# A change to a kernel

A Trainium2 kernel in raw Bass. Each change is traced through the code before it is run; then its result is given, and at the end why.

## The inputs

From the reference program:

~~~python
kernel_name = 'mk_prb_d2_jaxref_r8_4bf721'
~~~

The reference program's inputs, by name, type and shape:

~~~text
L0_attn_x: float32 [2, 1024, 512]
L0_attn_Wqkv: float32 [512, 384]
L0_attn_bqkv: float32 [384]
L0_attn_Wo: float32 [128, 512]
L0_attn_bo: float32 [512]
L0_ffn_W_res: float32 [16, 512]
L0_ffn_W_pre: float32 [4, 512]
L0_ffn_W_post: float32 [4, 512]
L0_ffn_H_res_base: float32 [4, 4]
L0_ffn_H_pre_base: float32 [4]
L0_ffn_H_post_base: float32 [4]
L0_ffn_gate: float32 [1]
L0_ffn_W_branch: float32 [128, 128]
L1_attn_Wq: float32 [4096, 512]
L1_attn_Wk_down: float32 [256, 512]
L1_attn_Wv_down: float32 [256, 512]
L1_attn_Wk_up: float32 [1024, 256]
L1_attn_Wv_up: float32 [1024, 256]
L1_attn_Wo: float32 [512, 4096]
L1_ffn_weight: float32 [512, 512]
L1_ffn_lora_A: float32 [8, 512, 16]
L1_ffn_lora_B: float32 [8, 16, 512]
L1_ffn_gw1: float32 [32, 512]
L1_ffn_gb1: float32 [32]
L1_ffn_ln_gamma: float32 [32]
L1_ffn_ln_beta: float32 [32]
L1_ffn_gw2: float32 [8, 32]
L1_ffn_gb2: float32 [8]
~~~

## The kernel

This version passes the check below. Parts that the changes do not touch are left out, as marked.

~~~python
from contextlib import ExitStack
import numpy as np
import concourse.bass as bass
from concourse import mybir
F32 = mybir.dt.float32
F32R = mybir.dt.float32r
BF16 = mybir.dt.bfloat16
ALU = mybir.AluOpType
ACT = mybir.ActivationFunctionType
AX = mybir.AxisListType
P = 128
B, S, HID = 2, 1024, 512
N = B * S
NT = N // P
TB = S // P
CH = HID // P
D = 128
LN_EPS = 1e-5
RMS_EPS = 1.1920929e-07
NS = 4
NZ = NS * NS
NLOG = NZ + 2 * NS
# ... lines 23 to 28 stand in the diff
LATW = KV_HEADS * LAT
LC = LATW // P
KVW = KV_HEADS * D
EXP, TOPK, RANK = 8, 2, 16
GH = 4 * EXP
# ... lines 34 to 36 left out
SCALE = float(D) ** -0.5
MASKED = -1e30
class Shared:
    def __init__(self, nc):
        self.nc, self.own, self.cleared = nc, [], []
    def semaphore(self, name):
        self.own.append(self.nc.alloc_semaphore(name))
        return self.own[-1]
    def end_stage(self):
        while self.cleared:
            self.nc.release_semaphore(self.cleared.pop())
# ... lines 48 to 51 left out
XT, WQ, WO, REST, KEPT = 34, 66, 82, 98, 204
def placed(nc, name, kb, shape, dt=F32):
    return nc.alloc_sbuf_tensor_at(name, shape, dt, offset=BASE + int(kb * 1024))
class Column:
    def __init__(self, nc, kb, end):
        self.nc, self.at, self.end = nc, kb, end
    def __call__(self, name, shape, dt=F32):
        kb = self.at
        bytes_ = (2 if dt == BF16 else 4) * int(np.prod(shape[1:]))
        self.at += -(-bytes_ // 32) * 32 / 1024
        assert self.at <= self.end, (name, self.at, self.end)
        return placed(self.nc, name, kb, shape, dt)
def mm3(pe, out, terms, start=True, stop=True):
    n = len(terms)
    for i, (wh, wl, xh, xl) in enumerate(terms):
        pe.matmul(out, wh, xh, start=start and i == 0, stop=False)
        pe.matmul(out, wh, xl, start=False, stop=False)
        last = pe.matmul(out, wl, xh, start=False, stop=stop and i == n - 1)
# ... lines 70 to 72 left out
def split_weights(pool, m, w_hi, w, k, n, ok):
    pool.tensor_tensor(w[:, 0, k, :], f32(w[:, 1, k, :]), m.zero[:].to_broadcast([P, w.shape[3]]), ALU.add).then_inc(w_hi, 1)
    pool.wait_ge(w_hi, n)
    pool.tensor_tensor(w[:, 1, k, :], f32(w[:, 1, k, :]), f32(w[:, 0, k, :]), ALU.subtract).then_inc(ok, 1)
def layer0_project(nc, a, m, bank):
    with ExitStack() as ctx:
        def sem(name):
            return m.semaphore(name)
# ... lines 81 to 85 left out
        logs = Column(nc, 190, 194)
        wlogT_h, wlogT_l = logs("wlogT_h", [P, CH, P], F32R), logs("wlogT_l", [P, CH, P], F32R)
        sb = Column(nc, 196, 207.8)
# ... lines 89 to 99 left out
        xn, x1 = m.xn0, m.acc
# ... lines 101 to 126 left out
        def _(pool):
# ... lines 128 to 135 left out
            pool.tensor_tensor(wqkv2_l[:], wqkv, f32(wqkv2_h[:]), ALU.subtract).then_inc(wq_lo, 1)
            def rms_of(n):
                cols = slice(TQ * n, TQ * n + TQ)
                pool.wait_ge(ssq_ok, TQ * (n + 1))
                pool.tensor_scalar(tmpv[:, 1, cols], ssq[:, cols], 1.0 / HID, RMS_EPS, ALU.mult,
                                   ALU.add).then_inc(rms_in, 1)
                pool.wait_ge(rms_in, n + 1)
                pool.tensor_tensor(rms[:, cols], tmpv[:, 1, cols], mhalf[:, cols], ALU.pow).then_inc(rms_ok, 1)
            for n in range(4):
                cols = slice(TQ * n, TQ * n + TQ)
                pool.wait_ge(mv_done, TQ * (n + 1))
                pool.tensor_scalar(tmpv[:, 0, cols], mv[:, cols, 1], 1.0, LN_EPS, ALU.mult,
                                   ALU.add).then_inc(var_eps, 1)
# ... lines 149 to 158 left out
        def _(dve):
            def stats(n):
                dve.wait_ge(x_in[n], 16)
                for t in range(TQ * n, TQ * n + TQ):
                    dve.bn_stats(st[:, t, :], x1[:, t, :]).then_inc(st_done, 1)
# ... lines 164 to 166 left out
            def norm(n):
# ... lines 168 to 170 left out
                for t in range(TQ * n, TQ * n + TQ):
                    if t == TQ * n:
                        dve.wait_ge(mv_done, TQ * n + TQ)
                    dve.tensor_scalar(xn[:, t, :], x1[:, t, :], mv[:, t, 0:1], rstd[:, t:t + 1], ALU.subtract,
                                      ALU.mult).then_inc(xn_ok, 1)
            def low_xT(n):
                for t in range(TQ * n, TQ * n + TQ):
                    dve.wait_ge(xT_hi, t + 1)
                    cols = slice(t * P, t * P + P)
                    dve.tensor_tensor(xT0_l[:, :, cols], bank[t % 2][:].rearrange("p (c t) -> p c t", c=CH),
                                      f32(xT0_h[:, :, cols]), ALU.subtract).then_inc(xT_lo, 1)
            def post(n):
                dve.wait_ge(rms_ok, n + 1)
                dve.wait_ge(lg_mm, n + 1)
                for k in range(TQ):
                    t = TQ * n + k
                    dve.scalar_tensor_tensor(out=m.logits[:, t, :], in0=bank[7][:, k * NLOG:(k + 1) * NLOG],
                                             scalar=rms[:, t:t + 1], in1=zbase, op0=ALU.mult,
                                             op1=ALU.add).then_inc(lg_ok, 1)
# ... lines 190 to 192 left out
            dve.tensor_tensor(wlogT_l[:], wlog[:], f32(wlogT_h[:]), ALU.subtract).then_inc(wl_lo, 1)
# ... lines 194 to 202 left out
        def _(act):
# ... lines 204 to 209 left out
            def high_xT(n):
# ... lines 211 to 214 left out
                for t in range(TQ * n, TQ * n + TQ):
# ... lines 216 to 218 left out
                    act.activation(junk[:], xn[:, t, :], ACT.Square, accum_out=ssq[:, t:t + 1]).then_inc(ssq_ok, 1)
# ... lines 220 to 244 left out
        def _(pe):
            pe.wait_ge(const, 5)
            def turn_x(n):
                for t in range(TQ * n, TQ * n + TQ):
# ... lines 249 to 251 left out
                    for c in range(CH):
                        last = pe.transpose(bank[t % 2][:, c * P:(c + 1) * P], xn[:, t, c * P:(c + 1) * P], m.ident[:])
                    last.then_inc(xT_mm, 1)
# ... lines 255 to 267 left out
            def post(n):
# ... lines 269 to 271 left out
                for k in range(TQ):
                    last = pe.transpose(bank[6][:, k * D:k * D + D], vT[:, k * P:k * P + P], m.ident[:])
                last.then_inc(v_mm, 1)
# ... lines 275 to 277 left out
                for k in range(TQ):
                    last = pe.transpose(bank[7][:, k * NLOG:(k + 1) * NLOG], lgT[:, k * P:k * P + P],
                                        m.ident[0:NLOG, 0:NLOG])
                last.then_inc(lg_mm, 1)
# ... lines 282 to 287 left out
                    post(s - 2)
def layer0_mix(nc, a, m, bank, bank2):
# ... lines 290 to 304 stand in the diff
        turned = Column(nc, 162, 178)
        pT, oT = turned("pT0", [P, PT_SLOTS, 512]), turned("oT0", [P, 512])
        wbr, wo0 = turned("wbr", [P, D]), turned("wo0", [P, HID])
        nmax, rsum, rinv = sb("nmax0", [P, NT, 2]), sb("rsum0", [P, NT]), sb("rinv0", [P, NT])
        shares = probs[:].rearrange("p a b c -> p (a b c)").rearrange("p (t n c) -> p t n c", t=NT, n=NS)
        xn, x1 = m.xn0, m.acc
        w_in, gate_ok, later = sem("b_w_in"), sem("b_gate"), sem("b_later")
        chain, chain_act = sem("b_chain"), sem("b_chainact")
# ... lines 313 to 318 stand in the diff
        RW_STEPS, HEAD_STEPS = 5, 11
        TURNS, WEIGHS = ((0, 1, 2), (3, 4), (5, 6), (7,)), ((0,), (1, 2), (3, 4), (5, 6, 7))
        rows = lambda x: x[:]
        cols = lambda x: x[:].rearrange("p t i j -> p t j i")
# ... lines 323 to 336 stand in the diff
        def _(sp):
            sp.dma_start(wbr[:], a["w_branch"]).then_inc(w_in, 16)
            sp.dma_start(wo0[:], a["w_out0"]).then_inc(w_in, 16)
            sp.dma_start(gate[:, 0:1], a["gate"]).then_inc(w_in, 16)
# ... lines 341 to 343 left out
            sp.dma_start(m.xn_s, xn[:, TB:NT, :]).then_inc(later, 16)
            sp.wait_ge(y_ok, 4)
            sp.dma_start(m.y_s, y[:, TB:NT, :]).then_inc(later, 16)
            sp.wait_ge(later, 32)
        @block.gpsimd
        def _(pool):
            pool.wait_ge(chain, RW_STEPS)
            for t in range(NT):
                pool.tensor_tensor(shares[:, t, :, :], xn[:, t, :].rearrange("p (n c) -> p n c", n=NS),
                                   rw[:, t, 0, :].unsqueeze(2).to_broadcast([P, NS, D]), ALU.mult).then_inc(xp_ok, 1)
            for part, count in enumerate(CHUNKS):
                pool.wait_ge(k_ok, part + 1)
                have = 2 * CHUNKS[0] * part + part + 1
                with pool.Fori(0, count) as it:
                    for half in range(2):
                        for k in range(PARTS):
# ... lines 360 to 365 stand in the diff
            def after(ins):
                done[0] += 1
                ins.then_inc(chain, 1)
                dve.wait_ge(chain, done[0])
# ... lines 370 to 372 left out
            pq = m.logits[:, :, NZ:NLOG].rearrange("p t (k n) -> p t k n", k=2)
            wide = lambda x: x[:].unsqueeze(3).to_broadcast([P, NT, 2, NS])
            after(dve.tensor_reduce(rwm[:], pq, AX.X, ALU.max))
            after(dve.tensor_tensor(rw[:], pq, wide(rwm), ALU.subtract))
# ... lines 377 to 385 left out
            after(dve.tensor_reduce(u[:], rows(Z), AX.X, ALU.max))
            after(dve.tensor_tensor(T[:], Z[:], over_rows(u), ALU.subtract))
            assert done[0] == HEAD_STEPS
            after_act()
            after(dve.tensor_reduce(sm[:], rows(T), AX.X, ALU.add))
            after_act()
            after(dve.tensor_tensor(u[:], u[:], lrow[:], ALU.add))
            after(dve.tensor_tensor(Z[:], Z[:], over_rows(u), ALU.subtract))
            after(dve.tensor_reduce(v[:], cols(Z), AX.X, ALU.max))
            after(dve.tensor_tensor(T[:], Z[:], over_cols(v), ALU.subtract))
            after_act()
# ... lines 397 to 403 stand in the diff
                dve.wait_ge(smax, 2 * t + 1)
                dve.tensor_scalar(nmax[:, t, 1:2], nmax[:, t, 0:1], SCALE, None, ALU.mult).then_inc(smax, 1)
            def invert(t):
                dve.wait_ge(p_exp, t + 1)
                dve.reciprocal(rinv[:, t:t + 1], rsum[:, t:t + 1]).then_inc(p_inv, 1)
            def add_heads(t):
                dve.wait_ge(wo_mm, t + 1)
                dve.wait_ge(p_inv, t + 1)
                dve.scalar_tensor_tensor(out=x1[:, t, :], in0=bank[7 - t % 2][:], scalar=rinv[:, t:t + 1], in1=x1[:, t, :],
                                         op0=ALU.mult, op1=ALU.add).then_inc(x1_ok, 1)
            between = {}
            for t in range(NT):
# ... lines 416 to 429 stand in the diff
                    for k in range(PARTS):
                        by = turned_part(part_of(T, k)) if half % 2 else part_of(T, k)
                        dve.wait_ge(scaled[k], half + 1)
                        dve.tensor_reduce(part_of(sm, k), by, AX.X, ALU.add).then_inc(summed[k], 1)
                        dve.wait_ge(summed[k], half + 1)
                        dve.reciprocal(part_of(col if half % 2 else row, k), part_of(sm, k)).then_inc(factor_ok[k], 1)
                    for step, t in between.pop(half, ()):
                        step(t)
                for k in range(PARTS):
# ... lines 439 to 466 stand in the diff
                act.wait_ge(chain, at)
                act.activation(out, in_, func).then_inc(chain_act, 1)
            chain_step(2, rw[:], rw[:], ACT.Exp)
            act.wait_ge(w_in, 48)
            act.activation(gate[:, 1:2], gate[:, 0:1], ACT.Exp, scale=-1.0).then_inc(gate_ok, 1)
            at = HEAD_STEPS
            chain_step(at, T[:], T[:], ACT.Exp)
            at += 1
            chain_step(at, lrow[:], sm[:], ACT.Ln)
# ... lines 476 to 482 stand in the diff
                act.activation(quarter, bank[6][:], ACT.Copy).then_inc(xpT_ok, 1)
                act.wait_ge(y_mm, n + 1)
# ... lines 485 to 494 stand in the diff
                        for j in TURNS[qt]:
                            n = TB * (unit - 1) + j
# ... lines 497 to 500 left out
                    if unit < UNITS:
                        t = UQ * unit + qt
                        act.wait_ge(smax, 2 * t + 2)
                        act.activation(probs[:, unit % 2, qt, :], bank2[2 + 2 * (t % 2)], ACT.Exp, bias=nmax[:, t, 1:2],
                                       scale=SCALE, accum_out=rsum[:, t:t + 1]).then_inc(p_exp, 1)
                        if t == 8:
                            logs()
                if unit:
                    act.wait_ge(pv_mm, TB * unit)
                    act.activation(oT[:], bank[6][:], ACT.Copy).then_inc(o_ok, 1)
            act.wait_ge(m.ffn_in, 16 * 5)
            for high, low in m.right[0]:
                act.activation(high[:], f32(low[:]), ACT.Copy).then_inc(m.ffn_hi, 1)
        @block.tensor
        def _(pe):
            for n in range(4):
# ... lines 517 to 519 left out
                for k in range(4):
                    for j in range(NS):
                        last = pe.matmul(bank[6][:, k * P:(k + 1) * P], shares[:, 4 * n + k, j, :], m.ident[:], start=j == 0, stop=j == NS - 1)
                last.then_inc(xp_mm, 1)
                pe.wait_ge(xpT_ok, n + 1)
                if n:
                    pe.wait_ge(y_ok, n)
                for k in range(4):
                    last = pe.matmul(bank[7][:, k * P:(k + 1) * P], y[:, 4 * n + k, :], wbr[:], start=True, stop=True)
                last.then_inc(y_mm, 1)
            for unit in range(UNITS + 1):
                b, bp = unit * UQ // TB, (unit - 1) * UQ // TB
                for qt in range(UQ):
                    if unit < UNITS:
# ... lines 534 to 536 left out
                        for half in range(2):
                            ks = slice(b * S + 512 * half, b * S + 512 * half + 512)
                            last = pe.matmul(bank[2 + 2 * (t % 2) + half][:], m.q0[:, t * P:t * P + P], m.k0[:, ks], start=True, stop=True)
                        last.then_inc(s_mm, 1)
                    if unit:
# ... lines 542 to 548 left out
                        if qt == 0:
                            pe.wait_ge(p_exp, UQ * unit)
                            turn(0)
                            turn(1)
                        for j in WEIGHS[qt]:
                            n = TB * (unit - 1) + j
                            pe.wait_ge(t_ok, n + 1)
                            if j == 0 and unit > 1:
                                pe.wait_ge(x1_ok, UQ * (unit - 1))
# ... lines 558 to 561 left out
                if unit:
                    pe.wait_ge(o_ok, unit)
                    for t in range(UQ * unit - UQ, UQ * unit):
                        if t >= 2:
                            pe.wait_ge(x1_ok, t - 1)
                        qs = slice(t % UQ * P, t % UQ * P + P)
                        pe.matmul(bank[7 - t % 2][:], oT[:, qs], wo0[:], start=True, stop=True).then_inc(wo_mm, 1)
def layer1_inputs(nc, a, m, bank, b):
    with ExitStack() as ctx:
        def sem(name):
            return m.semaphore(f"c{b}_{name}")
        def at(name, kb, shape, dt=F32):
# ... lines 574 to 576 left out
        x1 = m.acc[:, TB * b:TB * b + TB, :]
# ... lines 578 to 582 left out
        SLOTS = 4
        xn, st_kv = at("xn1", 162, [P, TB, HID]), at("kv_out", 162, [P, SLOTS, 2, 512], F32R)
# ... lines 585 to 587 left out
        col = Column(nc, 194, KEPT)
        sb = lambda name, shape, dt=F32: col(f"{name}{b}", shape, dt)
# ... lines 590 to 605 left out
        st_done, mv_done, var_eps, rstd_ok, xn_ok = sem("st"), sem("mv"), sem("var"), sem("rstd"), sem("xn")
# ... lines 607 to 609 left out
        chain, hvar, hrstd, diff, ediff, cnt_mm = (sem(n) for n in ("chain", "hvar", "hrstd", "diff", "ediff", "cnt"))
# ... lines 611 to 624 left out
        def _(sp):
# ... lines 626 to 642 left out
            for w, (kind, i, n) in enumerate(ups):
                sp.wait_ge(kv_lo, w + 1)
                if kind == "k":
                    sp.dma_start(m.k_s[b * KV_HEADS + n, :, :, i * 512:i * 512 + 512], f32(st_kv[:, w % SLOTS])).then_inc(stored[w % SLOTS], 16)
# ... lines 647 to 668 left out
        def _(pool):
# ... lines 670 to 673 left out
            def split_low(high, low):
                pool.tensor_tensor(low, f32(low), f32(high), ALU.subtract).then_inc(w_lo, 1)
# ... lines 676 to 710 left out
        def _(dve):
# ... lines 712 to 734 left out
            def low_latent(d):
                dve.wait_ge(dn_hi, d + 1)
                for high, low, src in latent_parts(d, bank[DOWN_BANKS[d % 3]]):
                    last = dve.tensor_tensor(low, src, f32(high), ALU.subtract)
# ... lines 739 to 744 left out
            def after(ins):
                nonlocal steps
                steps += 1
                ins.then_inc(chain, 1)
                dve.wait_ge(chain, steps)
# ... lines 750 to 831 left out
            if final:
# ... lines 833 to 839 left out
                for n in range(2 * HALVES):
# ... lines 841 to 852 left out
                    dve.tensor_tensor(m.tw[:], src, bank[0][:], ALU.mult).then_inc(tw_ok, 1)
                    dve.wait_ge(tw_hi, n + 1)
                    dve.tensor_tensor(m.tw_l[:], m.tw[:], f32(m.tw_h[:]), ALU.subtract).then_inc(tw_lo, 1)
                    for t in range(TQ * n, TQ * n + TQ):
# ... lines 857 to 859 left out
                        dve.tensor_tensor(m.acc[:, t, :], m.acc[:, t, :], bank[MAIN_BANKS[t % 2]][:], ALU.add).then_inc(lora_ok, 1)
        @block.scalar
        def _(act):
# ... lines 863 to 873 left out
            def high_latent(d):
                act.wait_ge(dn_mm, d + 1)
                for high, _, src in latent_parts(d, bank[DOWN_BANKS[d % 3]]):
                    last = act.activation(high, src, ACT.Copy)
                last.then_inc(dn_hi, 1)
# ... lines 879 to 889 left out
            for w in range(len(ups)):
# ... lines 891 to 895 left out
                if w == GATE_EXP:
                    act.wait_ge(diff, 1)
                    act.activation(tg[:, 1, :], best[:], ACT.Exp).then_inc(ediff, 1)
# ... lines 899 to 905 left out
        def _(pe):
            def turn_x(t):
# ... lines 908 to 910 left out
                for c in range(CH):
                    last = pe.transpose(bank[t % 2][:, c * P:(c + 1) * P], xn[:, t, c * P:(c + 1) * P], m.ident[:])
                last.then_inc(xT_mm, 1)
# ... lines 914 to 936 left out
            def turn_h(n):
# ... lines 938 to 940 left out
                for k in range(TQ):
                    last = pe.transpose(bank[7][:, k * GH:(k + 1) * GH], hT[:, k * P:(k + 1) * P], m.ident[0:GH, 0:GH])
                last.then_inc(ht_mm, 1)
# ... lines 944 to 997 left out
            if final:
                pe.wait_ge(diff, 2)
                pe.matmul(bank[4][:, 0:TOPK * EXP], m.ones[:], m.counts[:, 0], start=True, stop=True).then_inc(cnt_mm, 1)
                for n in range(2 * HALVES):
# ... lines 1002 to 1006 left out
                    for k in range(TQ):
                        last = pe.transpose(bank[0][:, k * P:(k + 1) * P], m.wexp[:, k, :, :].rearrange("p e r -> p (e r)"), m.ident[:])
                    last.then_inc(wx_mm, 1)
# ... lines 1010 to 1018 left out
def layer1_attention(nc, a, m, bank, bank2, out, b):
    with ExitStack() as ctx:
# ... lines 1021 to 1026 stand in the diff
        xT = m.xT[b]
        wq, wo, wq_in, wq_ok, wo_in = m.wq[b], m.wo[b], m.wq_in[b], m.wq_ok[b], m.wo_in[b]
        keys = sb("keys", [P, 2, S], F32R)
        vals = sb("vals", [P, 2, TB, D], F32R)
        q = sb("q", [P, 2, REP, S], F32R)
        probs = [sb("probs_even", [P, REP, S]), sb("probs_odd", [P, REP, S - P])]
        causal = sb("causal", [P, S], BF16)
        PT_SLOTS = 3
        pT = sb("pT", [P, PT_SLOTS, 2, REP * P], F32R)
        oT = sb("oT", [P, 2, 2, REP * P], F32R)
        free = sb("free", [P, 4])
        nmax, rsum, rinv = (sb(n, [P, TB, REP]) for n in ("nmax", "rsum", "rinv"))
# ... lines 1039 to 1041 left out
        s_mm, s_max, p_exp, p_inv, p_ok, p_last = (sem("e_" + n) for n in ("s_mm", "s_max", "p_exp", "p_inv", "p_ok", "p_last"))
        t_mm, t_hi, t_lo, pv_mm = (sem("e_" + n) for n in ("t_mm", "t_hi", "t_lo", "pv_mm"))
        o_hi, o_lo, w_mm, x_add = (sem("e_" + n) for n in ("o_hi", "o_lo", "w_mm", "x_add"))
        stored, causal_ok, s_seen = sem("e_stored"), sem("e_causal"), sem("e_s_seen")
        mixes_later = b < B - 1
# ... lines 1047 to 1053 stand in the diff
        T0, PV0, O0, X0 = 2, PT_SLOTS, 1, 1
        def first_tile(u):
            return sum(TB - k for k in range(u))
# ... lines 1057 to 1071 left out
        def steps(last):
            order, due = [], []
            def emit(*step):
                if step[0] == "turn" and step[2] == 0:
                    ours = [d for d in due if d[1][0] in ("probs", "norm") and d[1][1] == step[1]]
# ... lines 1077 to 1172 left out
        def _(sp):
            def load(dst, src):
                return sp.dma_start(f32(dst), src)
            def keys_of(g, k):
                return m.k_s[b * KV_HEADS + g, :, k, :]
            def vals_of(g, k, half):
                return m.v_s[b, :, k, 4 * half:4 * half + 4, g, :]
            def later_loads(t):
                if t:
                    sp.wait_ge(mixed, 2 * (NS + 1) * t)
                sp.dma_start(later_x[:], m.xn_s[:, t, :]).then_inc(later_in, 16)
                sp.dma_start(later_y[:], m.y_s[:, t, :]).then_inc(later_in, 16)
            def loads(it, g):
                sp.wait_ge(q_mm, it * QS + QS)
                load(wq[:, 1], m.wq_s[g]).then_inc(wq_in, 16)
                sp.wait_ge(pv_mm, it * TILES + (PV0 + first_tile(4)))
                for k in range(2):
                    load(vals[:, k, 4:8, :], vals_of(g, k, 1)).then_inc(v_in[1], 16)
                sp.wait_ge(s_mm, it * SC + SC)
                for k in (1, 0):
                    load(keys[:, k, :], keys_of(g, k)).then_inc(k_in, 16)
                sp.wait_ge(pv_mm, it * TILES + (PV0 + TILES))
                for k in range(2):
                    load(vals[:, k, 0:4, :], vals_of(g, k, 0)).then_inc(v_in[0], 16)
                sp.wait_ge(w_mm, it * TB + TB)
                load(wo[:, 1], m.wo_s[g]).then_inc(wo_in, 16)
            for k in range(2):
                load(keys[:, k, :], keys_of(0, k)).then_inc(k_in, 16)
            for half in (1, 0):
                for k in range(2):
                    load(vals[:, k, 4 * half:4 * half + 4, :], vals_of(0, k, half)).then_inc(v_in[half], 16)
            if b == B - 1:
                sp.dma_start(out[0].rearrange("(t p) c -> p t c", p=P), m.acc[:, 0:TB, :]).then_inc(stored, 16)
            if mixes_later:
# ... lines 1207 to 1214 stand in the diff
                if b == B - 1:
                    sp.dma_start(out[b, i * P:i * P + P, :], m.acc[:, TB * b + i, :]).then_inc(stored, 16)
# ... lines 1217 to 1219 left out
        def _(pool):
# ... lines 1221 to 1228 left out
            def mixing(t):
                x = m.acc[:, TB * (b + 1) + t, :].rearrange("p (i c) -> p i c", i=NS)
                pool.wait_ge(later_in, 32 * (t + 1))
                for j in range(NS + 1):
                    n = 2 * ((NS + 1) * t + j)
                    stream = later_x[:, j * D:(j + 1) * D] if j < NS else later_y[:]
                    weight = m.mix[:, TB * (b + 1) + t, :, j] if j < NS else m.rw[:, TB * (b + 1) + t, 1, :]
                    if n:
# ... lines 1237 to 1243 stand in the diff
            def body(it, last, beside=iter(())):
                for kind, *arg in steps(last):
                    if kind == "wo parts":
                        pool.wait_ge(wo_in, it * 16 + 16)
                        split_weights(pool, m, m.w_hi[b], wo, arg[0], it * (CH + REP) + (CH + arg[0] + 1), wo_ok)
                    if kind == "wq parts":
                        pool.wait_ge(wq_in, it * 16 + 32)
                        split_weights(pool, m, m.w_hi[b], wq, arg[0], it * (CH + REP) + (CH + REP + arg[0] + 1), wq_ok)
                    if kind == "norm" and arg[1] < REP - 1:
                        u, h = arg
# ... lines 1254 to 1267 stand in the diff
                body(ITERS - 1, True)
        @block.vector
        def _(dve):
            def query_low(k, n, first=False):
                h, cols = q_place(k)
# ... lines 1273 to 1279 stand in the diff
                        h = arg[1]
                        off, n, _ = columns(u)
                        dve.wait_ge(s_mm, it * SC + (REP * u + h + 1))
                        dve.sem_inc(s_seen, 1)
                        row = bank2[2 * (h % 2)][:, off:off + n]
                        dve.tensor_tensor_reduce(out=row, in0=row, in1=causal[:, S - n:S], scale=-1.0, scalar=-2 * MASKED, op0=ALU.add,
                                                 op1=ALU.min, accum_out=nmax[:, u, h:h + 1]).then_inc(s_max, 1)
                    elif kind == "norm":
# ... lines 1288 to 1293 stand in the diff
                            dve.tensor_scalar(p, p, rinv[:, u, h:h + 1], None, ALU.mult).then_inc(p_last, 1)
                    elif kind == "turn":
                        n = first_tile(u) + arg[1]
                        dve.wait_ge(t_hi, it * TILES + (n + 1))
                        dve.tensor_tensor(pT[:, n % PT_SLOTS, 1, :], bank[T_BANK + n % 2], f32(pT[:, n % PT_SLOTS, 0, :]),
                                          ALU.subtract).then_inc(t_lo, 1)
                    elif kind == "heads":
                        dve.wait_ge(o_hi, it * TB + (u + 1))
                        dve.tensor_tensor(oT[:, u % 2, 1, :], bank[O_BANK], f32(oT[:, u % 2, 0, :]), ALU.subtract).then_inc(o_lo, 1)
                    elif kind == "add":
                        x = m.acc[:, TB * b + TB - 1 - u, :]
                        dve.wait_ge(w_mm, it * TB + (u + 1))
                        dve.tensor_tensor(x, x, w_bank(u), ALU.add).then_inc(x_add, 1)
                    elif kind == "qparts":
                        query_low(u, it * QS + (REP + u + 1))
# ... lines 1309 to 1317 stand in the diff
                h, cols = q_place(k)
                act.wait_ge(q_mm, n)
                act.activation(q[:, 0, h, cols], q_bank(k, first), ACT.Copy, scale=SCALE).then_inc(q_hi, 1)
            def body(it, last):
                for kind, *arg in steps(last):
                    u = arg[0]
                    if kind == "probs":
                        h = arg[1]
                        off, n, _ = columns(u)
# ... lines 1327 to 1332 stand in the diff
                        act.wait_ge(t_mm, it * TILES + (n + 1))
                        act.activation(pT[:, n % PT_SLOTS, 0, :], bank[T_BANK + n % 2], ACT.Copy).then_inc(t_hi, 1)
                    elif kind == "heads":
                        act.wait_ge(pv_mm, it * TILES + (PV0 + first_tile(u + 1)))
                        act.activation(oT[:, u % 2, 0, :], bank[O_BANK], ACT.Copy).then_inc(o_hi, 1)
                    elif kind == "qparts":
# ... lines 1339 to 1347 stand in the diff
                h, cols = q_place(k)
                hs = slice(h * D, h * D + D)
                return mm3(pe, q_bank(k, first), [(wq[:, 0, c, hs], wq[:, 1, c, hs], xT[:, 0, c, cols], xT[:, 1, c, cols]) for c in chunks],
                           start=0 in chunks, stop=CH - 1 in chunks)
            def body(it, last):
                for kind, *arg in steps(last):
# ... lines 1354 to 1423 left out
            with pe.Fori(0, ITERS - 1) as it:
                body(it, False)
            body(ITERS - 1, True)
def program(nc, a, out):
    with ExitStack() as ctx:
# ... lines 1429 to 1431 left out
        m = Shared(nc)
# ... lines 1433 to 1442 stand in the diff
        m.gw1_s, m.la_s, m.lb_s = internal("gw1_copy", (P, CH, P)), internal("la_copy", (P, CH, P)), internal("lb_copy", (P, HID))
        m.wf_s, m.dn_s = internal("wf_copy", (P, CH, HID)), internal("dn_copy", (P, CH, HID))
        m.up_s = internal("up_copy", (P, 2, LC, KVW))
        m.COPIES = 6 + 2 * KV_HEADS
# ... lines 1447 to 1449 left out
        m.k_s = internal("k_parts", (B * KV_HEADS, P, 2, S))
        m.v_s = internal("v_parts", (B, P, 2, TB, KV_HEADS, D))
# ... lines 1452 to 1528 left out
~~~

## The check

Each version is built for the chip and then run in the instruction-level simulator with its race detector on. The run must end, and the outputs must be finite and agree with the reference within bounds. A version can fail by a data race, a semaphore race, a deadlock, NaN or inf, wrong values, a read of memory that it has not written, or a refusal by the build. The simulator fills memory that was never written with NaN and refuses most reads of bytes that still belong to an earlier tile.

## Change 1, to the kernel above

~~~diff
--- before.py
+++ after.py
@@ -23,6 +23,7 @@
 TAU = 0.1
 SINKHORN_ITERS = 50
 SINKHORN_CHUNK = 25
+LATER_CHUNKS, LATER_HALVES = (20, 29), (20, 20, 18, 20, 20)
 HEADS, KV_HEADS = 32, 8
 REP = HEADS // KV_HEADS
 LAT = D // 4
@@ -290,15 +291,15 @@
     with ExitStack() as ctx:
         def sem(name):
             return m.semaphore(name)
-        sb = Column(nc, 196, 207.8)
+        sb = Column(nc, 196, KEPT)
         UQ = 4
         UNITS = NT // UQ
         PARTS = 2
-        Z, K = (sb(n, [P, NT, NS, NS]) for n in ("sk_z", "sk_k"))
-        T, rw = m.mix, m.rw
+        Z, K = sb("sk_z", [P, NT, NS, NS]), sb("sk_k", [P, TB, NS, NS])
+        T, rw, gate = m.mix, m.rw, m.gate
         sm, row, col, lrow, lcol, u, v = (sb(n, [P, NT, NS]) for n in ("sk_s", "sk_row", "sk_col", "sk_lr", "sk_lc", "sk_u", "sk_v"))
         rws, rwm = sb("rw_s", [P, NT, 2]), sb("rw_m", [P, NT, 2])
-        gate = sb("gate", [P, 4])
+        product = sb("product0", [P, NS, D])
         probs = placed(nc, "probs0", XT, [P, 2, UQ, S])
         y = placed(nc, "y", 154, [P, NT, D])
         PT_SLOTS = 3
@@ -313,6 +314,7 @@
         scaled, summed, factor_ok = ([sem(f"b_{n}{i}") for i in range(PARTS)] for n in ("scaled", "summed", "factor"))
         k_ok, factors, logs_ok, z_ok, mix_ok = sem("b_k"), sem("b_factors"), sem("b_logs"), sem("b_z"), sem("b_mix")
         xp_ok, xp_mm, xpT_ok, y_mm, y_ok = (sem("b_" + n) for n in ("xp", "xpmm", "xpT", "ymm", "y"))
+        pooled = sem("b_pooled")
         s_mm, smax, p_exp, p_inv = (sem("b_" + n) for n in ("smm", "smax", "pexp", "pinv"))
         t_mm, t_ok, pv_mm = (sem("b_" + n) for n in ("tmm", "t", "pv"))
         o_ok, wo_mm, x1_ok, mixed = (sem("b_" + n) for n in ("o", "womm", "x1", "mixed"))
@@ -323,14 +325,15 @@
         over_rows = lambda x: x[:].unsqueeze(3).to_broadcast([P, NT, NS, NS])
         over_cols = lambda x: x[:].unsqueeze(2).to_broadcast([P, NT, NS, NS])
         def part_of(x, k):
-            return x[:, k * (NT // PARTS):(k + 1) * (NT // PARTS)]
+            return x[:, k * (TB // PARTS):(k + 1) * (TB // PARTS)]
         def wide_rows(x):
-            return x.unsqueeze(3).to_broadcast([P, NT // PARTS, NS, NS])
+            return x.unsqueeze(3).to_broadcast([P, x.shape[1], NS, NS])
         def wide_cols(x):
-            return x.unsqueeze(2).to_broadcast([P, NT // PARTS, NS, NS])
+            return x.unsqueeze(2).to_broadcast([P, x.shape[1], NS, NS])
         def turned_part(x):
             return x.rearrange("p t i j -> p t j i")
-        PER_UNIT = 23
+        PER_UNIT = 27
+        BY_POOL = 2
         CHUNKS = (SINKHORN_ITERS - 1 - SINKHORN_CHUNK, SINKHORN_CHUNK)
         block = ctx.enter_context(nc.Block())
         @block.sync
@@ -360,6 +363,22 @@
                             factor = wide_rows(part_of(row, k)) if half else wide_cols(part_of(col, k))
                             pool.wait_ge(factor_ok[k], it * 2 + (have + half))
                             pool.tensor_tensor(part_of(T, k), part_of(K, k), factor, ALU.mult).then_inc(scaled[k], 1)
+            pool.wait_ge(mix_ok, 1)
+            for t in range(TB - BY_POOL, TB):
+                x = x1[:, t, :].rearrange("p (i c) -> p i c", i=NS)
+                pool.wait_ge(x1_ok, t + 1)
+                for j in range(NS + 1):
+                    n = 2 * ((NS + 1) * (t - (TB - BY_POOL)) + j)
+                    stream = xn[:, t, j * D:(j + 1) * D] if j < NS else y[:, t, :]
+                    weight = T[:, t, :, j] if j < NS else rw[:, t, 1, :]
+                    if j == NS:
+                        pool.wait_ge(y_ok, t // 4 + 1)
+                    if n:
+                        pool.wait_ge(pooled, n)
+                    pool.tensor_tensor(product[:], stream.unsqueeze(1).to_broadcast([P, NS, D]),
+                                       weight.unsqueeze(2).to_broadcast([P, NS, D]), ALU.mult).then_inc(pooled, 1)
+                    pool.wait_ge(pooled, n + 1)
+                    pool.tensor_tensor(x, x, product[:], ALU.add).then_inc(pooled, 1)
         @block.vector
         def _(dve):
             done = [0, 0]
@@ -397,7 +416,8 @@
             after(dve.tensor_reduce(sm[:], cols(T), AX.X, ALU.add))
             after_act()
             after(dve.tensor_tensor(v[:], v[:], lcol[:], ALU.add))
-            after(dve.tensor_tensor(Z[:], Z[:], over_cols(v), ALU.subtract))
+            after(dve.tensor_tensor(Z[:, 0:TB], Z[:, 0:TB], wide_cols(v[:, 0:TB]), ALU.subtract))
+            after(dve.tensor_tensor(m.z1[:], Z[:, TB:NT], wide_cols(v[:, TB:NT]), ALU.subtract))
             def maximum(t):
                 dve.wait_ge(s_mm, t + 1)
                 dve.tensor_reduce(nmax[:, t, 0:1], bank2[2 + 2 * (t % 2)], AX.X, ALU.max, negate=True).then_inc(smax, 1)
@@ -416,14 +436,13 @@
                 unit, k = t // UQ, t % UQ
                 between.setdefault(PER_UNIT * unit + 4 * k, []).append((maximum, t))
                 between.setdefault(PER_UNIT * unit + 4 * k + 3, []).append((invert, t))
-                behind = PER_UNIT * (unit + 1) + 16 if unit + 1 < UNITS else 2 * sum(CHUNKS) - UQ
-                between.setdefault(behind + k, []).append((add_heads, t))
+                between.setdefault(PER_UNIT * (unit + 1) + 14 + k, []).append((add_heads, t))
             for part, count in enumerate(CHUNKS):
                 before = 2 * CHUNKS[0] * part
                 if part:
                     dve.wait_ge(logs_ok, 2)
-                    after(dve.tensor_tensor(Z[:], Z[:], over_rows(lrow), ALU.add))
-                    dve.tensor_tensor(Z[:], Z[:], over_cols(lcol), ALU.add).then_inc(z_ok, 1)
+                    after(dve.tensor_tensor(Z[:, 0:TB], Z[:, 0:TB], wide_rows(lrow[:, 0:TB]), ALU.add))
+                    dve.tensor_tensor(Z[:, 0:TB], Z[:, 0:TB], wide_cols(lcol[:, 0:TB]), ALU.add).then_inc(z_ok, 1)
                 for k in range(PARTS):
                     dve.memset(part_of(col, k), 1.0).then_inc(factor_ok[k], 1)
                 for half in range(before, before + 2 * count):
@@ -439,28 +458,32 @@
                     dve.wait_ge(factor_ok[k], before + part + 1 + 2 * count)
                 if part == 0:
                     dve.sem_inc(factors, 1)
-            assert not between
-            after(dve.tensor_tensor(T[:], K[:], over_rows(row), ALU.mult))
-            after(dve.tensor_tensor(T[:], T[:], over_cols(col), ALU.mult))
-            mix = T[:].rearrange("p t i j -> p t (i j)")
+            ours = T[:, 0:TB]
+            after(dve.tensor_tensor(ours, K[:], wide_rows(row[:, 0:TB]), ALU.mult))
+            after(dve.tensor_tensor(ours, ours, wide_cols(col[:, 0:TB]), ALU.mult))
+            mix = ours.rearrange("p t i j -> p t (i j)")
             after(dve.tensor_scalar(mix, mix, gate[:, 2:3], None, ALU.mult))
             dve.tensor_scalar(mix[:, :, 0:NZ:NS + 1], mix[:, :, 0:NZ:NS + 1], gate[:, 3:4], None, ALU.add).then_inc(mix_ok, 1)
             dve.wait_ge(mix_ok, 1)
-            mixes = 0
-            last_op = {t: (x1_ok, t + 1) for t in range(NT)}
-            for k in range(0, TB, 2):
+            mixes, at = 0, 2 * sum(CHUNKS)
+            ready = {t: (x1_ok, t + 1) for t in range(NT)}
+            for k in range(0, TB - BY_POOL, 2):
                 for j in range(NS + 1):
                     for t in (k, k + 1):
                         if j == NS:
                             dve.wait_ge(y_ok, t // 4 + 1)
-                        dve.wait_ge(*last_op[t])
+                        dve.wait_ge(*ready[t])
                         for i in range(NS):
                             into = x1[:, t, i * D:i * D + D]
                             dve.scalar_tensor_tensor(out=into, in0=xn[:, t, j * D:(j + 1) * D] if j < NS else y[:, t, :],
                                                      scalar=T[:, t, i, j:j + 1] if j < NS else rw[:, t, 1, i:i + 1], in1=into,
                                                      op0=ALU.mult, op1=ALU.add).then_inc(mixed, 1)
                         mixes += NS
-                        last_op[t] = mixed, mixes
+                        ready[t] = mixed, mixes
+                        for step, unit_tile in between.pop(at, ()):
+                            step(unit_tile)
+                        at += 1
+            assert not between, (at, between)
         @block.scalar
         def _(act):
             def chain_step(at, out, in_, func):
@@ -476,7 +499,9 @@
             chain_step(at + 4, T[:], T[:], ACT.Exp)
             chain_step(at + 5, lcol[:], sm[:], ACT.Ln)
             act.wait_ge(chain, at + 7)
-            act.activation(K[:], Z[:], ACT.Exp).then_inc(k_ok, 1)
+            act.activation(K[:], Z[:, 0:TB], ACT.Exp).then_inc(k_ok, 1)
+            act.wait_ge(chain, at + 8)
+            act.activation(m.k1[:], m.z1[:], ACT.Exp)
             for n in range(4):
                 quarter = y[:, 4 * n:4 * n + 4, :].rearrange("p t d -> p (t d)")
                 act.wait_ge(xp_mm, n + 1)
@@ -485,10 +510,10 @@
                 act.activation(quarter, bank[7][:], ACT.Copy).then_inc(y_ok, 1)
             def logs():
                 act.wait_ge(factors, 1)
-                act.activation(lrow[:], row[:], ACT.Ln).then_inc(logs_ok, 1)
-                act.activation(lcol[:], col[:], ACT.Ln).then_inc(logs_ok, 1)
+                act.activation(lrow[:, 0:TB], row[:, 0:TB], ACT.Ln).then_inc(logs_ok, 1)
+                act.activation(lcol[:, 0:TB], col[:, 0:TB], ACT.Ln).then_inc(logs_ok, 1)
                 act.wait_ge(z_ok, 1)
-                act.activation(K[:], Z[:], ACT.Exp).then_inc(k_ok, 1)
+                act.activation(K[:], Z[:, 0:TB], ACT.Exp).then_inc(k_ok, 1)
             for unit in range(UNITS + 1):
                 for qt in range(UQ):
                     if unit:
@@ -1021,6 +1046,7 @@
         def sem(name):
             return m.semaphore(f"{name}{b}")
         HALF = S // 2
+        ITERS = KV_HEADS
         named = Column(nc, REST, KEPT)
         def sb(name, shape, dt=F32):
             return named(f"{name}{b}", shape, dt)
@@ -1047,7 +1073,20 @@
         if mixes_later:
             later_x, later_y, product = sb("later_x", [P, HID]), sb("later_y", [P, D]), sb("product", [P, NS, D])
             later_in, mixed = sem("e_later_in"), sem("e_mixed")
-        ITERS = KV_HEADS
+            scaled, summed, factor_ok = sem("e_scaled"), sem("e_summed"), sem("e_factor")
+            logs_ok, z_ok, k_ok, share, share_ok = (sem("e_" + n) for n in ("logs", "z", "k", "share", "share_ok"))
+            halves, turning, mixing_from = sum(LATER_HALVES), 2, len(LATER_HALVES)
+            assert halves == 2 * sum(LATER_CHUNKS) and sum(LATER_HALVES[:turning]) == 2 * LATER_CHUNKS[0]
+            over_rows = lambda x: x[:].unsqueeze(3).to_broadcast([P, TB, NS, NS])
+            over_cols = lambda x: x[:].unsqueeze(2).to_broadcast([P, TB, NS, NS])
+            T1 = m.mix[:, TB * (b + 1):TB * (b + 2)]
+            tiles_of = {5: (0, 1, 2), 6: (3, 4, 5), 7: (6, 7)}
+            def halves_of(it):
+                return iter(range(sum(LATER_HALVES[:it]), sum(LATER_HALVES[:it + 1])))
+            def first_pause(it):
+                return 2 if it == turning else 1
+            def factors(half):
+                return half + 1 + (half >= 2 * LATER_CHUNKS[0])
         QS = 2 * REP
         SC = TB * REP
         TILES = TB * (TB + 1) // 2
@@ -1207,8 +1246,10 @@
                 later_loads(0)
             for it in range(ITERS - 1):
                 loads(it, it + 1)
-                if mixes_later:
-                    later_loads(it + 1)
+                if mixes_later and it + 1 >= mixing_from:
+                    for t in tiles_of[it + 1]:
+                        if t + 1 < TB:
+                            later_loads(t + 1)
             for u in range(TB):
                 i = TB - 1 - u
                 sp.wait_ge(x_add, X0 + TB * (ITERS - 1) + u + 1)
@@ -1237,7 +1278,6 @@
                         pool.wait_ge(mixed, n)
                     pool.tensor_tensor(product[:], stream.unsqueeze(1).to_broadcast([P, NS, D]),
                                        weight.unsqueeze(2).to_broadcast([P, NS, D]), ALU.mult).then_inc(mixed, 1)
-                    yield
                     pool.wait_ge(mixed, n + 1)
                     pool.tensor_tensor(x, x, product[:], ALU.add).then_inc(mixed, 1)
                     yield
@@ -1254,14 +1294,25 @@
                         p = probs[u % 2][:, h, 0:(TB - u) * P]
                         pool.wait_ge(p_inv, it * SC + (REP * u + h + 1))
                         pool.tensor_tensor(p, p, rinv[:, u, h:h + 1].to_broadcast([P, (TB - u) * P]), ALU.mult).then_inc(p_ok, 1)
-                        if h == REP - 2 and 2 <= u:
-                            next(beside, None)
+                        if mixes_later and u >= first_pause(it):
                             next(beside, None)
                 for _ in beside:
                     pass
+            def scaling(it):
+                for half in halves_of(it):
+                    if half == 2 * LATER_CHUNKS[0]:
+                        pool.wait_ge(k_ok, 1)
+                    pool.wait_ge(factor_ok, factors(half))
+                    pool.tensor_tensor(T1, m.k1[:], over_rows(m.row1) if half % 2 else over_cols(m.col1), ALU.mult).then_inc(scaled, 1)
+                    yield
+            def mixings(it):
+                if it == mixing_from:
+                    pool.wait_ge(share_ok, 1)
+                for t in tiles_of[it]:
+                    yield from mixing(t)
             if mixes_later:
                 for it in range(ITERS):
-                    body(it, it == ITERS - 1, mixing(it))
+                    body(it, it == ITERS - 1, scaling(it) if it < mixing_from else mixings(it))
             else:
                 with pool.Fori(0, ITERS - 1) as it:
                     body(it, False)
@@ -1273,7 +1324,29 @@
                 dve.wait_ge(q_hi, n)
                 dve.scalar_tensor_tensor(out=q[:, 1, h, cols], in0=q_bank(k, first), scalar=SCALE, in1=f32(q[:, 0, h, cols]),
                                          op0=ALU.mult, op1=ALU.subtract).then_inc(q_lo, 1)
-            def body(it, last):
+            def factor(half):
+                dve.wait_ge(scaled, half + 1)
+                by = T1 if half % 2 == 0 else T1.rearrange("p t i j -> p t j i")
+                dve.tensor_reduce(m.sm1[:], by, AX.X, ALU.add).then_inc(summed, 1)
+                dve.wait_ge(summed, half + 1)
+                dve.reciprocal((m.col1 if half % 2 else m.row1)[:], m.sm1[:]).then_inc(factor_ok, 1)
+            def recentre():
+                dve.wait_ge(logs_ok, 2)
+                dve.tensor_tensor(m.z1[:], m.z1[:], over_rows(m.lrow1), ALU.add).then_inc(z_ok, 1)
+                dve.wait_ge(z_ok, 1)
+                dve.tensor_tensor(m.z1[:], m.z1[:], over_cols(m.lcol1), ALU.add).then_inc(z_ok, 1)
+                dve.memset(m.col1[:], 1.0).then_inc(factor_ok, 1)
+            def finish():
+                mix = T1.rearrange("p t i j -> p t (i j)")
+                dve.wait_ge(factor_ok, factors(halves))
+                dve.tensor_tensor(T1, m.k1[:], over_rows(m.row1), ALU.mult).then_inc(share, 1)
+                dve.wait_ge(share, 1)
+                dve.tensor_tensor(T1, T1, over_cols(m.col1), ALU.mult).then_inc(share, 1)
+                dve.wait_ge(share, 2)
+                dve.tensor_scalar(mix, mix, m.gate[:, 2:3], None, ALU.mult).then_inc(share, 1)
+                dve.wait_ge(share, 3)
+                dve.tensor_scalar(mix[:, :, 0:NZ:NS + 1], mix[:, :, 0:NZ:NS + 1], m.gate[:, 3:4], None, ALU.add).then_inc(share_ok, 1)
+            def body(it, last, beside=iter(())):
                 for kind, *arg in steps(last):
                     u = arg[0]
                     if kind == "max":
@@ -1288,6 +1361,15 @@
                         h = arg[1]
                         dve.wait_ge(p_exp, it * SC + (REP * u + h + 1))
                         dve.reciprocal(rinv[:, u, h:h + 1], rsum[:, u, h:h + 1]).then_inc(p_inv, 1)
+                        if mixes_later and (u, h) == (1, 0):
+                            if it == turning:
+                                recentre()
+                            if it == mixing_from:
+                                finish()
+                        if mixes_later and h < REP - 1 and (u, h) > (first_pause(it), 0):
+                            half = next(beside, None)
+                            if half is not None:
+                                factor(half)
                         if h == REP - 1:
                             p = probs[u % 2][:, h, 0:(TB - u) * P]
                             dve.wait_ge(p_inv, it * SC + (REP * u + h + 1))
@@ -1309,9 +1391,14 @@
             for k in range(REP):
                 query_low(REP + k, k + 1, True)
             dve.wait_ge(causal_ok, 2)
-            with dve.Fori(0, ITERS - 1) as it:
-                body(it, False)
-            body(ITERS - 1, True)
+            if mixes_later:
+                dve.memset(m.col1[:], 1.0).then_inc(factor_ok, 1)
+                for it in range(ITERS):
+                    body(it, it == ITERS - 1, halves_of(it))
+            else:
+                with dve.Fori(0, ITERS - 1) as it:
+                    body(it, False)
+                body(ITERS - 1, True)
         @block.scalar
         def _(act):
             def query_high(k, n, first=False):
@@ -1327,6 +1414,9 @@
                         act.wait_ge(s_max, it * SC + (REP * u + h + 1))
                         act.activation(probs[u % 2][:, h, 0:n], bank2[2 * (h % 2)][:, off:off + n], ACT.Exp, scale=-1.0,
                                        bias=nmax[:, u, h:h + 1], accum_out=rsum[:, u, h:h + 1]).then_inc(p_exp, 1)
+                        if mixes_later and it == turning and (u, h) == (1, REP - 1):
+                            act.wait_ge(z_ok, 2)
+                            act.activation(m.k1[:], m.z1[:], ACT.Exp).then_inc(k_ok, 1)
                     elif kind == "turn":
                         n = first_tile(u) + arg[1]
                         act.wait_ge(pv_mm, it * TILES + (n + 1))
@@ -1339,9 +1429,17 @@
                         query_high(u, it * QS + (REP + u + 1))
             for k in range(REP):
                 query_high(REP + k, k + 1, True)
-            with act.Fori(0, ITERS - 1) as it:
-                body(it, False)
-            body(ITERS - 1, True)
+            if mixes_later:
+                for it in range(ITERS):
+                    if it == turning:
+                        act.wait_ge(factor_ok, factors(2 * LATER_CHUNKS[0] - 1) + 1)
+                        act.activation(m.lrow1[:], m.row1[:], ACT.Ln).then_inc(logs_ok, 1)
+                        act.activation(m.lcol1[:], m.col1[:], ACT.Ln).then_inc(logs_ok, 1)
+                    body(it, it == ITERS - 1)
+            else:
+                with act.Fori(0, ITERS - 1) as it:
+                    body(it, False)
+                body(ITERS - 1, True)
         @block.tensor
         def _(pe):
             def queries(k, chunks, first=False):
@@ -1433,10 +1531,14 @@
         m.acc = placed(nc, "acc", 0, [P, NT, HID])
         consts = Column(nc, 32, XT)
         m.ident, m.ones, m.zero = consts("ident", [P, P]), consts("ones", [P, P]), consts("zero", [P, 1])
+        m.z1 = consts("later_z", [P, TB, NS, NS])
+        m.sm1, m.row1, m.col1 = (consts(n, [P, TB, NS]) for n in ("later_sum", "later_row", "later_col"))
         kept = Column(nc, KEPT, 207.8)
         m.pick, m.counts = kept("pick", [P, B, TB, TOPK, EXP]), kept("counts", [P, B, TOPK * EXP])
         m.allowed = kept("allowed", [P, TOPK, EXP])
         m.mix, m.rw = kept("mix", [P, NT, NS, NS]), kept("rw", [P, NT, 2, NS])
+        m.k1, m.gate = kept("later_k", [P, TB, NS, NS]), kept("gate", [P, 4])
+        m.lrow1, m.lcol1 = kept("later_lrow", [P, TB, NS]), kept("later_lcol", [P, TB, NS])
         def internal(name, shape):
             return nc.dram_tensor(name, shape, F32, kind="Internal").ap()
         m.wq_s, m.wo_s = internal("wq_copy", (KV_HEADS, P, CH, REP * D)), internal("wo_copy", (KV_HEADS, P, REP, HID))
~~~

### Trace

1. Diff in order.
 - Constants: `LATER_CHUNKS, LATER_HALVES = (20, 29), (20, 20, 18, 20, 20)`.
 - `layer0_mix` buffers: `sb` now ends at `KEPT`, K shrinks to `[P, TB, NS, NS]`, gate becomes `m.gate`, `product0` and semaphore `b_pooled` are new.
 - Helpers: `part_of` divides TB, `wide_*` use `x.shape[1]`, `PER_UNIT` goes 23 to 27, `BY_POOL = 2`.
 - Pool: mixes tiles 6 and 7 after the Sinkhorn loop.
 - Vector: Z's last subtraction is split into Z[0:TB] and `m.z1`; `add_heads` keys change; the mixing loop covers tiles 0 to 5 and pops leftover `between` steps.
 - Scalar: K from half of Z, `m.k1` from `m.z1`, `logs` on TB tiles.
 - `layer1_attention`: batch 1's Sinkhorn runs beside batch 0's attention, with `scaled`, `summed`, `factor_ok`, `logs_ok`, `z_ok`, `k_ok`, `share`, `share_ok`; loops are unrolled when `mixes_later`.
 - `program`: new `m.z1, m.sm1, m.row1, m.col1, m.k1, m.gate, m.lrow1, m.lcol1`.

2. Does the space hold?
 - `consts`, 32 to 34 KiB: 512 + 512 + 32 + 512 + 3*128 = 1952 of 2048 bytes.
 - `kept`, 204 to 207.8: pick 1024, counts 128, allowed 64, mix 1024, rw 512, k1 512, gate 32, lrow1 and lcol1 256, in all 3552 of 3891 bytes.
 - `sb` in `layer0_mix`, 196 to 204: Z 1024, K 512, seven vectors 1792, rws and rwm 256, product 2048, nmax/rsum/rinv 256, in all 5888 of 8192 bytes.
 All three sums fit.

3. Does the chain numbering survive the split subtraction? HEAD_STEPS is 11, and the sum makes 12, which is `at` for `lrow`. The vector engine then does u 13, Z 14, v 15, T 16 (`at + 4`), sum 17 (`at + 5`), v 18, Z[0:TB] 19, z1 20. The scalar engine waits `at + 7` = 19 for K and `at + 8` = 20 for k1. Both numbers match the instruction each needs, and each `after` waits before the next starts.

4. Are operand shapes legal? `part_of(T, k)` and `part_of(K, k)` are four tiles, and `wide_rows` takes 4 from `x.shape[1]`; for `v[:, TB:NT]` it gives 8, matching `m.z1`. The pool's new operands in `layer0_mix`, x1, xn, T, y, rw and product, are SBUF, so the Trainium skill's ban on GpSimd in PSUM is not touched there.

5. The changed schedule of `between`. Keys for `maximum` are `PER_UNIT * unit + 4 * k`:
 - unit 0: 0, 4, 8, 12.
 - unit 1: 27, 31, 35, 39.
 - unit 2: 54, 58, 62, 66 (formerly 46, 50, 54, 58).
 - unit 3: 81, 85, 89, 93.
 `add_heads` keys are 41 to 44, 68 to 71, 95 to 98, 122 to 125. After 98 halves, the mixing loop runs `at` from 98 through 127 (3 pairs * 5 * 2 = 30), so every key is popped and `assert not between` is met when the code is traced.

6. Does moving unit 2 cross the re-centring point? `CHUNKS` is (24, 25). Part 0 runs halves 0 to 47, then `dve.sem_inc(factors, 1)`; part 1 begins with `dve.wait_ge(logs_ok, 2)` before half 48. `logs_ok` is incremented only in `logs()`, called by the scalar engine under `if t == 8:`. That call stands after `act.wait_ge(smax, 2 * t + 2)`, here 18, and after the exponential of tile 8.

7. Values by hand. `smax` gets two increments per `maximum(t)`: negated maximum, then scaling. By half 47 the last maximum executed is t = 7 at half 39, so `smax` is 16. `maximum(8)` sits at half 54, in part 1, behind `dve.wait_ge(logs_ok, 2)`. The vector queue holds there, as the wait precedes half 48 in its own program. The scalar engine in unit 2, qt 0 needs `smax >= 18` and reaches `logs()` only afterwards. Thus `logs_ok` stays 0 and `smax` stays 16.

8. Could another line break this cycle? `factors` is already incremented, but the scalar engine reads it inside `logs()`, which it has not entered. No other printed line increments `smax`, and the diff leaves the placement of `logs()` alone. With the old 23, `maximum(8)` was at 46, still in part 0, which explains why `t == 8` was a workable place. The cycle now closes on every schedule.

9. Remaining stage: do both engines take the same number of halves in attention? Halves sum to 98 = 2*49, and the first two sum to 40. In pool's `body`, slots with `u >= first_pause(it)` and h < 3 number 21 for pause 1 (20 needed) and 18 for iteration 2. On the vector side `(u, h) > (first_pause(it), 0)` with h < 3 gives 2 + 18 = 20 for pause 1, but 2 + 15 = 17 for pause 2, against 18 halves.

10. The vector `body` ends with `query_low(u, ...)` and no printed line drains `beside`, so half 57 appears to be dropped on that side. `factor_ok` would reach 2 + 57 = 59, while pool's half 58 waits for `factors(58)` = 60 and the vector engine's `factor(58)` waits for `scaled >= 59`, with 58 given. This looks like a second circular wait, met only if the first were absent.

11. Other checks. Pool's mixing of tiles 6 and 7 waits `x1_ok` 7 and 8, produced by `add_heads` at 70 and 71, and `pooled` orders each product and add on Pool, whose consecutive instructions need such waits by the Trainium skill. Tiles 6 and 7 are not mixed by the vector engine. The `m.gate` bytes lie in `kept`, so they outlive the stage.

12. Weighing: space, shapes and chain numbers hold. The first fault met is the circular wait in `layer0_mix` at half 48: vector on `logs_ok`, scalar on `smax`. It depends on no timing. The attention mismatch gives the same kind of failure later. The forecast is a deadlock.

Verdict before the run: it deadlocks (chance of passing: 3 in 100).

### Result

The version deadlocked.

~~~text
DeadlockException: Deadlock detected!
simulate(): machine quiescent with 59 timeline(s) still parked — deadlock:
  core 0 I-1510: parked on SemWait { wait: SyncWait { sync_type: semaphore, id: 153, ant_name: Some("b_logs"), wait_mode: sem_ge_imm, wait_value: Some(2), wait_reg: None }, receive_overhead_ns: 7 }
[cut]
~~~

## Trying a fix

Steps 6 and 7 find it. The message, cut after its first entry, shows a wait on `b_logs` for 2, the vector engine's before half 48. `logs()` must precede the `smax` wait of tile 8, yet follow unit 1's `o_ok`, which halves 41 to 44 need. Step 10's dropped half 57 needs a vector-side drain.

~~~diff
--- before.py
+++ after.py
@@ -526,9 +526,9 @@
                     if unit < UNITS:
                         t = UQ * unit + qt
+                        if t == 8:
+                            logs()
                         act.wait_ge(smax, 2 * t + 2)
                         act.activation(probs[:, unit % 2, qt, :], bank2[2 + 2 * (t % 2)], ACT.Exp, bias=nmax[:, t, 1:2],
                                        scale=SCALE, accum_out=rsum[:, t:t + 1]).then_inc(p_exp, 1)
-                        if t == 8:
-                            logs()
                 if unit:
                     act.wait_ge(pv_mm, TB * unit)
@@ -1389,4 +1389,6 @@
                     elif kind == "qparts":
                         query_low(u, it * QS + (REP + u + 1))
+                for half in beside:
+                    factor(half)
             for k in range(REP):
                 query_low(REP + k, k + 1, True)
~~~

At `logs()` the scalar engine now needs only halves 0 to 47, whose last maximum is tile 7 and whose `add_heads` are 0 to 3, all served earlier. The drain takes half 57 after the pool's slot (7, 2), so `factor_ok` reaches 60 for half 58. The main risk is hidden: the sync engine waits for `mixed` 30 before the loads of iteration 5, and the pool may reach its weight split first. That order rests on left-out steps. Chance of passing: 66 in 100.

The patched version deadlocked.

~~~text
DeadlockException: Deadlock detected!
simulate(): machine quiescent with 24 timeline(s) still parked — deadlock:
  core 0 I-10117: parked on SemWait { wait: SyncWait { sync_type: semaphore, id: 236, ant_name: Some("e_p_ok0"), wait_mode: sem_ge_reg, wait_value: None, wait_reg: Some("PE_tmp_10113") }, receive_overhead_ns: 12 }
  core 0 I-4075: parked on SemWait { wait: SyncWait { sync_type: semaphore, id: 250, ant_name: Some("e_mixed0"), wait_mode: sem_ge_imm, wait_value: Some(20), wait_reg: None }, receive_overhead_ns: 0 }
  core 0 I-4795: parked on SemWait { wait: SyncWait { sync_type: semaphore, id: 105, ant_name: Some("wq_in0"), wait_mode: sem_ge_imm, wait_value: Some(112), wait_reg: None }, receive_overhead_ns: 35 }
  core 0 I-4797: parked on DeviceAcquire { device: Engine { engine: Pool, component: WAIT_STAGE }, role: OTHER, parts: DeviceParts { mask: 65535, mode: 0 } }
[cut]
~~~

### A second try, on top of the first

The first fault and the dropped half are gone; another deadlock, which they hid, shows in iteration 5. The message is cut. `wq_in0` 112 is `it * 16 + 32` for `it` 5, waited for in the pool's "wq parts". `e_mixed0` 20 is the sync engine's wait in `later_loads(2)`. At `it` 4 the changed loop queues `later_loads` 1, 2 and 3 before `loads(5, 6)`, which brings that weight. The pool yields five times a tile, so `mixed` 20 comes at its tenth slot, behind the weight split. With tile 1's load kept first, the weight load must therefore stand between the loads of tiles 1 and 2. It stays behind tile 1's load, in case slot 6 gates the queries it waits for. The same holds in iteration 6 for tiles 4, 5 and 6; tile 7 follows the loop.

~~~diff
--- before.py
+++ after.py
@@ -1222,7 +1222,9 @@
                 sp.dma_start(later_x[:], m.xn_s[:, t, :]).then_inc(later_in, 16)
                 sp.dma_start(later_y[:], m.y_s[:, t, :]).then_inc(later_in, 16)
-            def loads(it, g):
+            def loads(it, g, tiles=()):
                 sp.wait_ge(q_mm, it * QS + QS)
                 load(wq[:, 1], m.wq_s[g]).then_inc(wq_in, 16)
+                for t in tiles:
+                    later_loads(t)
                 sp.wait_ge(pv_mm, it * TILES + (PV0 + first_tile(4)))
                 for k in range(2):
@@ -1246,9 +1248,10 @@
                 later_loads(0)
             for it in range(ITERS - 1):
-                loads(it, it + 1)
-                if mixes_later and it + 1 >= mixing_from:
-                    for t in tiles_of[it + 1]:
-                        if t + 1 < TB:
-                            later_loads(t + 1)
+                ahead = [t + 1 for t in tiles_of.get(it, ())] if mixes_later else []
+                for t in ahead[:1]:
+                    later_loads(t)
+                loads(it, it + 1, ahead[1:])
+            if mixes_later:
+                later_loads(TB - 1)
             for u in range(TB):
                 i = TB - 1 - u
~~~

The sync engine had passed `mixed` 10 when it stuck, so tile 1's load does not hold up the weight load, which now precedes the wait for 20. Tiles 2 and 3 then wait for slots 10 and 15, and the values and keys queued behind them serve the next iteration. Tiles 1 to 7 are still loaded once each, in order. The remaining risk is a left-out step that needs those loads earlier, or a later fault not yet reached. Chance of passing: 80 in 100.

The patched version passed the check.

The run confirms both patches together under the check; the patched version was not run on a chip. They cure the cycles and keep the whole change. Iterations 5 and 6 now hold back the value and key loads for `mixed`. Against "must therefore stand between": that the weight load must come before tile 2's load holds only while one queue issues both. That tile 1's load has to come first was a guess at left-out steps. The drain was not tested alone.

## Why change 1 failed

The rule comes from the code: an in-order queue must not wait for an increment that needs its own later instruction, whether directly or through another queue. Before the change, `maximum(8)` came ahead of the re-centring wait, and that protected `logs()`.

The second deadlock breaks the same rule through the sync queue: a load that the pool needs first may not stand behind a wait for the pool's later work. Before, `loads(it, it + 1)` preceded `later_loads(it + 1)`, which waited for one tile, mixed in iteration `it`. The change queued up to three tiles at once, ahead of the next iteration's weight load, and each of them waited for mixing that the next iteration had still to do. In iteration 5 the first of these waits, for `mixed` 10, was met; the second, for 20, was not, because the pool stood at its weight split. That the split comes before the tenth slot is shown by the message, since the order of the steps is left out.

A chip would hang too: the Trainium skill's page on debugging hangs names an unsatisfiable set of semaphore waits as a cause.

The trace in hindsight. The forecast was right. Step 7 decided it, and the numbers 16, 18, 48 and 54 recount.

Step 11 cites too widely in "whose consecutive instructions need such waits by the Trainium skill": the Trainium skill asks for one where a different core wrote the partitions read, and here product and add cover the same 128 partitions.

Step 10's second fault holds by count: 17 vector slots against 18 halves, then 59 against 60. No run shows it alone, since the first try mended it together with the `b_logs` cycle; the next run got past it to iteration 5.

The trace missed a third fault: it never follows the sync queue, where the regrouped `later_loads` stood ahead of the weight load. The first try's forecast named that risk, the second run showed it, and the patched version passed.

To carry over. When a change moves steps along a half counter or regroups loads in a queue, list which steps land on each side of every wait, and check that the engine supplying that wait needs none of the steps now behind it, directly or through another queue.
